# A change to a kernel

A Trainium2 kernel in raw Bass. Each change is traced through the code before it is run; then its result is given, and at the end why.

## The inputs

From the reference program:

~~~python
kernel_name = 'mk_gnn_ffn_d2_gnn_r32_637e79'
~~~

The reference program's inputs, by name, type and shape:

~~~text
x: float32 [3125, 256]
src: int32 [53125]
dst: int32 [53125]
L0_gnn_W: float32 [256, 256]
L0_gnn_att_src: float32 [4, 64]
L0_gnn_att_dst: float32 [4, 64]
L0_gnn_bias: float32 [256]
L0_ffn_W_gat: float32 [256, 16]
L0_ffn_att_src: float32 [4, 4]
L0_ffn_att_dst: float32 [4, 4]
L0_ffn_b_gat: float32 [16]
L0_ffn_ln_gamma: float32 [16]
L0_ffn_ln_beta: float32 [16]
L0_ffn_W1: float32 [4, 256, 512]
L0_ffn_b1: float32 [4, 512]
L0_ffn_W2: float32 [4, 512, 256]
L0_ffn_b2: float32 [4, 256]
L0_ffn_edge_index: int32 [2, 32768]
L1_gnn_W_in: float32 [256, 256]
L1_gnn_b_in: float32 [256]
L1_gnn_W_agg: float32 [3, 256, 256]
L1_gnn_W_self: float32 [3, 256, 256]
L1_gnn_b_hid: float32 [3, 256]
L1_gnn_W_out: float32 [256, 256]
L1_gnn_b_out: float32 [256]
L1_ffn_router_w: float32 [8, 256]
L1_ffn_w1: float32 [8, 256, 256]
L1_ffn_b1: float32 [8, 256]
L1_ffn_w2: float32 [8, 256, 256]
L1_ffn_b2: float32 [8, 256]
~~~

## The kernel

This version passes the check below. Parts that the changes do not touch are left out, as marked.

~~~python
import numpy as np
import concourse.bass as bass
from concourse import mybir
from contextlib import ExitStack, contextmanager
FP32 = mybir.dt.float32
F32R = mybir.dt.float32r
FP16 = mybir.dt.float16
BF16 = mybir.dt.bfloat16
I32 = mybir.dt.int32
ALU = mybir.AluOpType
ACT = mybir.ActivationFunctionType
AX = mybir.AxisListType.X
# ... lines 13 to 16 left out
HEADS = 4
# ... lines 18 to 20 left out
C2 = E2 // 128
# ... lines 22 to 28 left out
CHUNKS = 7
# ... lines 30 to 34 left out
W1, W2 = 512, 256
# ... lines 36 to 44 left out
SLOT = 5 * 500
# ... lines 46 to 54 left out
class Chain:
    def __init__(self, eng, sem):
        self.eng, self.sem, self.base, self.k = eng, sem, 0, 0
    def __call__(self, ins):
        self.need(self.mark(ins))
    def mark(self, ins):
        ins.then_inc(self.sem, 1)
        self.k += 1
        return self.k
    def need(self, k):
        self.eng.wait_ge(self.sem, self.base + k)
    @contextmanager
    def loop(self, turns, per):
        base, k = self.base, self.k
        with self.eng.Fori(0, turns) as i:
            self.base, self.k = base + (i * per + k), 0
            yield i
            assert self.k == per, (self.k, per)
        self.base, self.k = base, k + turns * per
def build_model(nc, x, src, dst, gat_W, gat_as, gat_ad, gat_b, rt_W, rt_as, rt_ad, rt_b, rt_gamma, rt_beta,
                f0_W1, f0_b1, f0_W2, f0_b2, rt_edges, gn_Win, gn_bin, gn_Wagg, gn_Wself, gn_bhid, gn_Wout,
                gn_bout, f1_router, f1_W1, f1_b1, f1_W2, f1_b2, out):
    ctx = ExitStack()
    with ctx:
        def sb(name, shape, dt=FP32):
            return ctx.enter_context(nc.sbuf_tensor(name, shape, dt))
        def shared(name, floats, *groups):
            def bytes_of(sh, dt):
                return -(-(2 if dt in (FP16, BF16) else 4) * int(np.prod(sh[1:])) // 32) * 32
            size = -(-4 * floats // 32) * 32
            with nc.sbuf_tensor(name, [128, size // 4], FP32) as first:
                pass
            out = [first]
            for n, group in enumerate(groups):
                stack = ctx if n == len(groups) - 1 else ExitStack()
                out.append([stack.enter_context(nc.sbuf_tensor(k, sh, dt)) for k, sh, dt in group])
                rest = size - sum(bytes_of(sh, dt) for _, sh, dt in group)
                assert rest >= 0, (name, n, rest)
# ... lines 93 to 112 left out
        X = RA[0:P, RA0 // 2:RA0 // 2 + T * D].rearrange("p (t d) -> p t d", d=D)
# ... lines 114 to 117 left out
        at = 0
        def below(n):
            nonlocal at
            at += n
            assert at <= RA0 // 2
            return RA[:, at - n:at]
        s16 = below(3 * T * 16)[0:P].rearrange("p (k t c) -> p k t c", k=3, t=T)
        at = 0
# ... lines 126 to 128 left out
        VR, (V,), (_, FW, ring2, V2, V2a, tab2, onehot2, onehot2f, virt2, virt2s), (_, _, gates0_T, b2_0), (XT, *piece, Z_lo, Wagg), (XT_hi, FW1, W1_hi, W1_lo, hh1_all, b2_1) = shared(
# ... lines 130 to 139 left out
        AM, (am, a32), (am2, RT), (hh_all,), (Z_hi,), (XT_lo,) = shared(
            "AM", 6500,
# ... lines 142 to 146 left out
        SC, (_, onehot1), (row1, Eh, EA, O, XC), (row2, R0, R1), (RD, scaled), (gates1_T,), (_, xn_s, xT_s) = shared(
# ... lines 148 to 159 left out
        idx2 = sb("idx2", [128, 2, 128], I32)
        val2 = sb("val2", [128, 2, 128], FP16)
# ... lines 162 to 168 left out
        ident = sb("ident", [128, 128])
# ... lines 170 to 172 left out
        before = sb("before", [128, 128])
# ... lines 174 to 176 left out
        const = sb("const", [128, 16])
        bits_i = sb("bits_i", [128, 8], I32)
        turn_sign = sb("turn_sign", [128, 8])
# ... lines 180 to 184 left out
        group2 = sb("group2", [128, 32])
        needed1 = sb("needed1", [128, 8], I32)
        needed2 = sb("needed2", [128, 8], I32)
# ... lines 188 to 190 left out
        event2 = sb("event2", [128, 32])
# ... lines 192 to 201 left out
        def carver(big):
            at = 0
            def take(n, dt=FP32):
                nonlocal at
                n += n % 2
                at += n
                assert at <= big.shape[1], at
                part = big[:, at - n:at]
                return part if dt == FP32 else part.bitcast(dt)
            return take
        take = carver(VR)
        zsrc = take(ZW)
        e_src, e_dst = take(C1, I32), take(C1, I32)
        pos_i = take(W1, I32)
        junk = take(T * D)[0:P].rearrange("p (t d) -> p t d", d=D)
        W264 = take(2 * 264)[:, 0:2 * 264].rearrange("p (k n) -> p k n", k=2)
# ... lines 218 to 227 stand in the diff
            s["t"] = [take(W) for _ in range(8)]
# ... lines 229 to 234 stand in the diff
        product = [take(J * HEADS * 65)[0:P, 0:J * HEADS * 65].rearrange("p (t h c) -> p t h c", t=J, h=HEADS) for _ in range(2)]
        e_src2, e_dst2 = take(W2, I32), take(W2, I32)
        rows_T = take(P)[0:HEADS * T, 0:P]
        virt = SC[0:32, 4136 + T * 32:4136 + T * 32 + HEADS * 260 + HEADS]
        F = SC[0:P, 4050:4050 + T * 40].rearrange("p (t h c) -> p t h c", h=HEADS, c=10)
        A_all = SC[0:P, 5100:5100 + T * 20].rearrange("p (t c) -> p t c", c=20)
# ... lines 241 to 249 stand in the diff
        hh1 = hh1_all[:, :].rearrange("p (u m n) -> p u m n", u=2, m=2)
        hidden = (hh, hh1)
        gates_T = (gates0_T, gates1_T)
# ... lines 253 to 256 left out
        bank = [ctx.enter_context(nc.psum_tensor(f"bank{k}", [128, 512], FP32)) for k in range(8)]
        ld_x = sem("ld_x")
        ld_gat = sem("ld_gat")
        ld_edges = sem("ld_edges")
        ld_edges2 = sem("ld_edges2")
# ... lines 262 to 274 left out
        dve_chain = sem("dve_chain")
# ... lines 276 to 280 left out
        NORM = [{k: sem(f"{k}_{i}") for k in names} for i, names in enumerate((("tr", "xT", "h", "hev"), ("xn", "tr", "xT", "h", "hev"), ("xn", "tr", "xT"), ("xn", "tr", "xT", "h", "hev")))]
# ... lines 282 to 285 left out
        asked = sem("asked")
        turned = sem("turned")
# ... lines 288 to 296 left out
        virt_ev = sem("virt_ev")
# ... lines 298 to 300 left out
        cells2_rdy = sem("cells2_rdy")
# ... lines 302 to 370 left out
        assert NZ1 * 2 * 128 * ZW == ACELLS and NZP * 128 * 1750 == PCELLS
# ... lines 372 to 389 left out
        def _(sp):
            def spread(to, of, landed):
                sp.dma_start(to[0:SPREAD], of[0:SPREAD]).then_inc(landed, 16)
                sp.dma_start(to[SPREAD:P], of[SPREAD:P]).then_inc(landed, 16)
            wk = "(k p) n -> p k n"
            sp.wait_ge(idx_mem, 2)
# ... lines 396 to 408 stand in the diff
            sp.dma_start(zeros, zsrc).then_inc(z_row, 16)
            sp.dma_start(W16[:, :, :], rt_W.rearrange(wk, p=128)).then_inc(ld_rt, 16)
            for k, a in enumerate((rt_as, rt_ad)):
                sp.dma_start(row16[:, k, :], a.rearrange("h c -> (h c)").partition_broadcast(P)).then_inc(ld_rt, 16)
            for k, a in enumerate((rt_b, rt_gamma, rt_beta)):
# ... lines 414 to 429 left out
            sp.wait_ge(virt_ev, HEADS + 1)
# ... lines 431 to 468 left out
            def zero_counts(a, b):
                cz = counts[0:PCELLS, 0].rearrange("(k p n) -> k p n", p=128, n=1750)
                for k in range(a, b):
# ... lines 472 to 478 stand in the diff
            for m in range(3):
                load_row(m)
# ... lines 481 to 514 left out
            sp.wait_ge(virt_ev, HEADS + 3)
# ... lines 516 to 528 left out
            def load_group2(c, i):
# ... lines 530 to 535 left out
                to = ring2[:, q % 6 * SLOT:q % 6 * SLOT + SLOT].rearrange("p (s n) -> p s n", s=5)
                sp.dma_start(to[:, :, 0:n], chunk_of(cells2, c)[:, 5 * i:5 * i + 5, 0:n]).then_inc(ld_a[q % 6], 16)
            def arrived2(c):
                sp.wait_ge(landed2, sp.value_load(needed2[0:1, c:c + 1], min_val=1, max_val=128))
# ... lines 540 to 570 left out
            sp.sem_inc(gn_mm, 1)
# ... lines 572 to 586 left out
        def _(pool):
# ... lines 588 to 590 left out
            pool.memset(ident[:, :], 0.0).then_inc(consts, 1)
# ... lines 592 to 597 left out
            pool.affine_select(out=ident[:, :], in_=ident[:, :], compare_op=ALU.not_equal, fill=1.0, base=0,
                               pattern=[[-1, 128]], channel_multiplier=1).then_inc(consts, 1)
            pool.affine_select(out=lower[:, :], in_=ones[:, :], compare_op=ALU.is_gt, fill=0.0, base=0,
                               pattern=[[-1, 128]], channel_multiplier=1).then_inc(consts, 1)
            pool.affine_select(out=tie[:, :, :], in_=tie[:, :, :], compare_op=ALU.is_gt, fill=0.0, base=0,
                               pattern=[[1, 8], [-1, 8]], channel_multiplier=0).then_inc(consts, 1)
            pool.affine_select(out=before[:, :], in_=before[:, :], compare_op=ALU.not_equal, fill=1.0, base=1,
                               pattern=[[-1, 128]], channel_multiplier=1).then_inc(consts, 1)
            pool.affine_select(out=behind[:, :], in_=behind[:, :], compare_op=ALU.not_equal, fill=1.0, base=-1,
# ... lines 607 to 610 left out
            pool.iota(pos_i, pattern=[[1, W1]], base=0, channel_multiplier=W1).then_inc(consts, 1)
            for to, rows, first in ((idx1, 4 * ROWS1, ACELLS), (idx2, 2 * 128, ACELLS), (idxp, 4 * ROWS1, PCELLS)):
                pool.iota(to[:, :, :].rearrange("p a r -> p (a r)"), pattern=[[128, rows]], base=first + 1, channel_multiplier=1).then_inc(consts, 1)
            pool.wait_ge(ld_gat, 64)
            parts = watt.rearrange("p k (h c) -> p k h c", c=64)
            for k, row in enumerate((row_as, row_ad)):
                pool.tensor_tensor(watt, W264[:, :, 0:D], row.unsqueeze(1).to_broadcast([128, 2, D]), ALU.mult).then_inc(att_steps, 1)
                pool.wait_ge(att_steps, 7 * k + 1)
                for i in range(5):
                    half = 32 >> i
                    pool.tensor_tensor(parts[:, :, :, 0:half], parts[:, :, :, 0:half], parts[:, :, :, half:2 * half], ALU.add).then_inc(att_steps, 1)
                    pool.wait_ge(att_steps, 7 * k + 2 + i)
                pool.tensor_tensor(W264[:, :, D + HEADS * k:D + HEADS * k + HEADS], parts[:, :, :, 0], parts[:, :, :, 1], ALU.add).then_inc(att_steps, 1)
                pool.wait_ge(att_steps, 7 * k + 7)
            pool.sem_inc(att_rdy, 1)
            def scatter(cells, at, number, done):
                pool.indirect_dma_start(
                    out=cells, out_offset=bass.IndirectOffsetOnAxis(ap=at, axis=0),
                    in_=number, in_offset=None).then_inc(done, 16)
            def settled(done, n, r, landed):
                pool.wait_ge(done[r % 3], 16 * n * (r // 3 + 1))
                pool.sem_inc(landed, 1)
# ... lines 633 to 642 left out
            pool.wait_ge(cells2_rdy, 1)
            for r in range(128):
                for a in range(2):
                    scatter(cells2, idx2[:, a, r:r + 1], val2[:, a, r:r + 1], sc2[r % 3])
# ... lines 647 to 662 left out
            pool.sem_inc(x_lo, 2)
# ... lines 664 to 674 left out
        def _(pe):
            mm = pe.matmul
            pe.wait_ge(consts, 15)
            def turn(n, of, W, by):
                pe.wait_ge(asked, n)
# ... lines 680 to 688 stand in the diff
                for n in range(a, b):
                    pe.wait_ge(mean0, n + 1)
                    if n >= 2:
                        pe.wait_ge(NORM[0]["xT"], n - 1)
                    for k in range(2):
                        last = pe.transpose(bank[n % 2][:, k * P:(k + 1) * P], X[:, n, k * 128:(k + 1) * 128], ident[0:P, 0:P])
                    last.then_inc(NORM[0]["tr"], 1)
                    if n:
                        first_product(n - 1)
                    if n == T - 1:
                        first_product(n)
# ... lines 700 to 706 left out
            def edges_of(n, s, W):
                pe.wait_ge(asked, n)
                mm(bank[4][:, 0:1], before[:, :], s["keys"][:, W:W + 1], start=True, stop=True)
                mm(bank[4][:, 1:2], behind[:, :], s["keys"][:, 1:2], start=True, stop=True).then_inc(turned, 1)
            def over_all(n, to, of):
                pe.wait_ge(asked, n)
                mm(to, ones[:, :], of, start=True, stop=True).then_inc(turned, 1)
            def turn_two(n, of, W):
                pe.wait_ge(asked, n)
                for k, t in enumerate(of):
                    for a in range(W // 128):
# ... lines 718 to 736 stand in the diff
            over_all(n + 3, bank[4][:, 0:8], scr128[1][:, 0:8])
            turn_two(n + 4, (s["t"][0], s["t"][1]), W1)
            over_all(n + 5, bank[4][:, 0:32], scr128[0][:, 0:32])
            turn_two(n + 6, (s["t"][0], s["t"][1]), W1)
# ... lines 741 to 746 stand in the diff
                    if h < HEADS:
                        last = mm(bank[h][0:32, 0:260], onehot1[0:P, t, :], V[0:P, t, h, :], start=t == 0, stop=t == T - 1)
# ... lines 749 to 766 stand in the diff
                s, n = order_of(c)[i], tiles_of(c)
                pe.wait_ge(cv_rdy, k + 1)
# ... lines 769 to 784 left out
            for m in range(CHUNKS * HEADS):
# ... lines 786 to 793 left out
                assert not rest
            def tiles(i, product=None, done=None):
                s = NORM[i]
                pe.sem_inc(s["tr"], 5)
                if product:
                    pe.sem_inc(s["h"], 2)
                with pe.Fori(0, G) as g:
                    def turn(j):
                        n = g * J + j
                        pe.wait_ge(s["xn"], n + 1)
                        pe.wait_ge(s["xT"], free(n, j))
                        for k in range(2):
                            last = pe.transpose(bank[j % 2][:, k * P:(k + 1) * P], xn_s[:, j, k * 128:(k + 1) * 128], ident[0:P, 0:P])
                        last.then_inc(s["tr"], 1)
# ... lines 808 to 812 left out
                    for j in range(J):
                        turn(j)
# ... lines 815 to 818 left out
            def with_weights(w, width):
                def product(j):
                    for k in range(2):
                        last = mm(bank[2 + j % 2][0:P, 0:width], xT_s[:, j % 2, k, :], w[:, k, :], start=k == 0, stop=k == 1)
                    return last
# ... lines 824 to 830 stand in the diff
            for t in range(T):
                last = mm(bank[7][0:16, 0:128], onehot2[0:P, t, :], V2[0:P, t, :, :].rearrange("p h c -> p (h c)"), start=t == 0, stop=t == T - 1)
# ... lines 833 to 839 left out
            def turn_back(c):
                n = tiles_of(c)
                pe.wait_ge(r_ev, 2 * c + 2)
                for d in range(n):
# ... lines 844 to 846 left out
                    pe.transpose(bank[4 + k % 2][0:P, 0:128], R0[:, d * P:(d + 1) * P], ident[:, :])
                    pe.transpose(bank[4 + k % 2][0:P, 128:192], R1[:, d * P:(d + 1) * P], ident[0:64, 0:64]).then_inc(r_tr, 1)
# ... lines 849 to 865 left out
            def experts(i, n_e, n_m, products, w2):
                s = EX[i]
                for t in range(T):
                    last = pe.transpose(bank[t // 4][0:n_e, (t % 4) * P:(t % 4 + 1) * P], gates[:, t, 0:n_e], ident[0:P, 0:P])
# ... lines 870 to 878 left out
                with pe.Fori(0, G) as g:
                    def up(e):
                        for m in range(n_m):
# ... lines 882 to 884 left out
                            for lo, width, bk in ((0, 3 * P, a), (3 * P, 2 * P, a + 1)):
                                width += width % 2
                                terms = [(w, x, k) for w, x in products for k in range(2)]
                                for n, (w, x, k) in enumerate(terms):
# ... lines 889 to 925 left out
            pe.sem_inc(pc_free, KQ - 1)
            pe.sem_inc(ag_mm, 1)
# ... lines 928 to 931 left out
            with pe.Fori(0, 3) as l:
# ... lines 933 to 940 left out
                pe.sem_inc(pe_steps, 1)
                with pe.Fori(0, NG) as g:
# ... lines 943 to 954 left out
                    pe.sem_inc(pe_steps, 1)
# ... lines 956 to 978 left out
                    FW1[:, 4096:8192].rearrange("p (e k n) -> p e k n", e=8, k=2))
        @block.scalar
# ... lines 981 to 986 stand in the diff
            for n in range(T):
                last = fn(junk[:, n, :], X[:, n, :], ACT.Copy, accum_out=ln[:, 0, n:n + 1])
# ... lines 989 to 1020 left out
            def tiles(i, wide=None, store=None, also=None):
                s = NORM[i]
                act.sem_inc(s["xT"], 2)
                if store:
                    act.sem_inc(s["hev"], 2)
                with act.Fori(0, G) as g:
                    def copy(j):
# ... lines 1028 to 1034 left out
                        if wide:
                            last = fn(wide(n), got, ACT.Copy)
# ... lines 1037 to 1039 left out
                    def take(j):
                        n = g * J + j
                        act.wait_ge(s["h"], n + 3)
                        store(j, n).then_inc(s["hev"], 1)
                    for j in range(J):
                        copy(j)
                        if store and j:
                            take(j - 1)
                    if store:
                        take(J - 1)
# ... lines 1050 to 1064 left out
            for h in range(HEADS):
                fn(virt[0:32, 260 * h:260 * h + 260], bank[h][0:32, 0:260], ACT.Copy).then_inc(virt_ev, 1)
            fn(virt[0:32, 1040:1044], bank[4][0:32, 0:HEADS], ACT.Copy).then_inc(virt_ev, 1)
# ... lines 1068 to 1118 left out
            tiles(1, wide=lambda n: tmajor[:, :, n, :],
# ... lines 1120 to 1126 left out
            fn(virt2[:, 128:192], bank[5][0:16, 0:64], ACT.Copy).then_inc(virt_ev, 1)
            act.wait_ge(virt_mm, HEADS + 3)
            fn(virt2s[:, :], bank[4][0:16, 0:HEADS], ACT.Copy).then_inc(virt_ev, 1)
# ... lines 1130 to 1146 left out
            def experts(i, n_e, n_m):
# ... lines 1148 to 1152 left out
                act.sem_inc(s["act"], 2)
# ... lines 1154 to 1172 left out
            tiles(2, wide=lambda n: tmajor[:, :, n, :])
            act.wait_ge(ld_gn, LD_GN)
            act.sem_inc(in_ev, 1)
# ... lines 1176 to 1180 left out
            for c in range(CHUNKS):
                if c:
                    act.wait_ge(deg_mm, c)
                for d in range(tiles_of(c)):
                    last = fn(diagt[:, d, :], ident[0:P, 0:P], ACT.Copy, scale=rdeg[:, TILES * c + d:TILES * c + d + 1])
                last.then_inc(deg_dg, 1)
            act.sem_inc(gn_rel, 1)
# ... lines 1188 to 1198 left out
            tiles(3, wide=lambda n: tmajor_hi[:, :, n, :], also=x_lo,
# ... lines 1200 to 1202 left out
            act.wait_ge(ld_f1, LD_F1)
            experts(1, 8, 2)
        @block.vector
# ... lines 1206 to 1223 stand in the diff
                step(ts(a, a, -ROUND, None, ALU.add))
            def node(n, p):
                step(ts(p, n, -12.0, 1.0 / T, ALU.add, ALU.mult))
                step(ts(p, p, ROUND, None, ALU.add))
                step(ts(p, p, -ROUND, None, ALU.add))
            def keys_of(s, source, target, C, to):
                n, p, m, q, c = (s["t"][k][:, 0:C] for k in range(5))
                dve.tensor_copy(n, source)
                step(dve.tensor_copy(m, target))
                ts(p, n, -12.0, 1.0 / T, ALU.add, ALU.mult)
                step(ts(q, m, -12.0, 1.0 / T, ALU.add, ALU.mult))
                ts(p, p, ROUND, None, ALU.add)
                step(ts(q, q, ROUND, None, ALU.add))
                ts(p, p, -ROUND, None, ALU.add)
                step(ts(q, q, -ROUND, None, ALU.add))
                stt(n, p, -24.9921875, n, ALU.mult, ALU.add)
                step(stt(m, q, -float(T), m, ALU.mult, ALU.add))
                step(ts(c, m, -1.5, 1.0 / TILES, ALU.add, ALU.mult))
                step(ts(c, c, ROUND, None, ALU.add))
                step(ts(c, c, -ROUND, None, ALU.add))
                step(stt(m, m, float(P), q, ALU.mult, ALU.add))
                step(stt(m, c, float(CS - TILES * P), m, ALU.mult, ALU.add))
                step(stt(to, n, 65536.0, m, ALU.mult, ALU.add))
# ... lines 1247 to 1295 stand in the diff
                    ts(bits_i[:, q:q + 1], consts_i[:, 0:1], q, 1, ALU.logical_shift_right, ALU.bitwise_and)
                ts(consts_i[:, 1:2], consts_i[:, 0:1], 2, None, ALU.logical_shift_right)
                step(ts(consts_i[:, 2:3], consts_i[:, 0:1], 3, None, ALU.logical_shift_right))
                dve.tensor_copy(turn_sign[:, :], bits_i[:, :])
                step(dve.tensor_copy(const[:, 0:3], consts_i[:, 0:3]))
                step(ts(ends[:, :], turn_sign[:, :], -2.0, 1.0, ALU.mult, ALU.add))
                dve.tensor_copy(turn_sign[:, 0:1], ends[:, 0:1])
                tt(turn_sign[:, 1:7], ends[:, 0:6], ends[:, 1:7], ALU.mult)
                step(dve.tensor_copy(turn_sign[:, 7:8], ends[:, 6:7]))
                for q in range(1, 8):
                    last = ts(turns[q - 1], ident[:, :], turn_sign[:, q:q + 1], None, ALU.mult)
                step(last)
            def numbers():
                c = lambda k: const[:, k:k + 1]
                ts(ends[:, :], ends_i[:, :], float(CS), None, ALU.mult)
                dve.tensor_copy(slot_row[:, :], slots_i[:, :])
                dve.tensor_copy(ident16[:, :], ident[:, :])
                dve.tensor_copy(sort1["pos"], pos_i)
# ... lines 1314 to 1316 left out
                step(ts(c(8), c(0), -float(W2), None, ALU.mult))
                tt(c(4), c(4), c(3), ALU.add)
                step(ts(c(9), c(8), 2.0, None, ALU.mult))
                step(ts(group1[:, :], sort1["pos"][:, 0:32], c(9), None, ALU.add))
                ts(group2[:, :], group1[:, :], c(2), None, ALU.is_equal)
                step(ts(group1[:, :], group1[:, :], c(1), None, ALU.is_equal))
                for r in sort1["run"]:
# ... lines 1324 to 1329 stand in the diff
            def factors_in(n):
                dve.wait_ge(top_mm, 2 * n + 2)
                top = cast([P, T, HEADS], bank[5][0:P, 0:HEADS], 1)
                tt(heads(2), heads(0), top, ALU.subtract)
# ... lines 1334 to 1347 stand in the diff
                    step(tt(ln[:, 4, :], ln[:, 4, :], ln[:, 3, :], ALU.add))
                    ts(hb[:, :, :, 64], cast([P, T, HEADS], ln[:, 4, :], 2), 0.5, None, ALU.mult)
                    step(dve.reciprocal(ln[:, 6, :], ln[:, 4, :]))
                    step(ts(ln[:, 5, :], ln[:, 6, :], 2.0, None, ALU.mult))
# ... lines 1352 to 1363 stand in the diff
                    dve.wait_ge(f_out, 1)
                    ts(heads(8), heads(7), -1.0, None, ALU.mult)
                    step(tt(heads(3), heads(5), cast([P, T, HEADS], ln[:, 5, :], 2), ALU.mult))
                    step(tt(heads(2), heads(3), heads(4), ALU.mult))
# ... lines 1368 to 1374 stand in the diff
                step(ts(ch, hi, -(CROWS - 1) / 2, 1.0 / CROWS, ALU.add, ALU.mult))
                step(ts(ch, ch, ROUND, None, ALU.add))
                step(ts(ch, ch, -ROUND, None, ALU.add))
                step(stt(row_of, ch, -float(CROWS), hi, ALU.mult, ALU.add))
                answered()
                tt(s["keys"][:, 0:1], bank[4][:, 0:1], ident[:, 0:1], ALU.subtract)
                step(tt(s["keys"][:, W + 1:W + 2], bank[4][:, 1:2], ident[:, 127:128], ALU.subtract))
                step(tt(s["differs"], s["keys"][:, 1:W + 2], s["keys"][:, 0:W + 1], ALU.not_equal))
                of, to = s["run"]
                step(tt(of[:, W // 2:], pos, s["differs"][:, 0:W], ALU.mult))
                d = 1
                while d < W:
                    step(tt(to[:, W // 2:], of[:, W // 2:], of[:, W // 2 - d:W // 2 - d + W], ALU.max))
                    of, to, d = to, of, 2 * d
                run = of[:, W // 2:]
                ask(ts(scr[0], ident[:, :], run[:, W - 1:W], None, ALU.mult))
                ask(ts(scr[1][:, 0:8], ends[:, :], s["keys"][:, 1:2], None, ALU.is_gt))
                answered()
                earlier = s["t"][0][:, 0:128]
                step(tt(earlier, bank[5][:, 0:128], lower[:, :], ALU.mult))
                step(dve.tensor_reduce(s["carry"][:, 0:1], earlier, AX, ALU.max))
                answered()
                ts(needed, bank[4][:, 0:8], 1.0, None, ALU.max)
                cnt, fl, rem, ev, end = s["a"], s["b"], s["ta"], s["tb"], s["t"][6]
                step(stt(cnt, run, s["carry"][:, 0:1], pos, ALU.max, ALU.subtract))
# ... lines 1400 to 1406 left out
                stt(end, K, float(ACELLS), s["differs"][:, 1:W + 1], ALU.is_lt, ALU.mult)
                step(stt(ev, K, float(ACELLS), fl, ALU.is_lt, ALU.mult))
                tt(fl, end, ev, ALU.is_gt)
# ... lines 1410 to 1412 left out
                ask(tt(s["t"][0], fl, rem, ALU.add))
                step(stt(ev, row_of, 1.0, ev, ALU.add, ALU.mult))
                step(dve.tensor_reduce(s["carry"][:, 0:1], ev, AX, ALU.max))
                ask(ts(scr[0][:, 0:32], group, s["carry"][:, 0:1], None, ALU.mult))
                answered()
                placed(s, W, idx, val, rows)
            def placed(s, W, idx, val, rows):
                dve.wait_ge(consts, 18)
                a = W // 128
                cell, number = (bank[6 + k][:, 0:W].rearrange("p (a r) -> p a r", r=128)[:, :, 0:rows] for k in range(2))
                none = s["b"].rearrange("p (a r) -> p a r", r=128)[:, :, 0:rows]
                step(stt(none, cell, 0.0, idx, ALU.is_equal, ALU.mult))
                stt(idx, cell, -1.0, none, ALU.add, ALU.add)
                step(dve.tensor_copy(val, number))
# ... lines 1427 to 1434 stand in the diff
            K, (hi, ch, row_of, col), end, cnt = s["keys"][:, 1:W1 + 1], (s["t"][k] for k in (2, 3, 4, 5)), s["t"][6], s["a"]
            f = s["t"][7]
# ... lines 1437 to 1448 left out
            tt(f, cnt, end, ALU.mult)
            answered()
            step(tt(onehot1[0:P], cast([P, T, 32], bank[4][0:P, 0:32], 1), cast([P, T, 32], slot_row[0:P, :], 2), ALU.is_equal))
            ask(stt(s["t"][0], col, 1.0, end, ALU.add, ALU.mult))
# ... lines 1453 to 1464 stand in the diff
            def product_of(g, k):
                tiles = slice(g * J, g * J + J)
# ... lines 1467 to 1473 left out
            for g in range(G):
                product_of(g, 1)
                last = step.mark(remainder(g, 0))
                if g + 1 < G:
                    step.need(last)
                    product_of(g + 1, 0)
                last = remainder(g, 1)
                if g + 1 < G:
# ... lines 1482 to 1498 stand in the diff
                        dve.wait_ge(ld_a[(5 * c + i) % 6], 16 * uses(5 * c + i))
                else:
# ... lines 1501 to 1517 left out
            def output(m):
# ... lines 1519 to 1536 left out
                rows = XC[:, :, :] if c < CHUNKS - 1 else X[:, T - 1:T, :]
                to = rows[:, :, 64 * h:64 * h + 64]
                last = stt(to, got, 0.0, to, ALU.max, ALU.add)
# ... lines 1540 to 1543 left out
                for d in range(n):
                    last = dve.bn_stats(stats[:, TILES * c + d, :], rows[:, d, :])
# ... lines 1546 to 1605 left out
            dve.tensor_tensor(onehot2[0:P], cast([P, T, SLOTS2], event2[0:P, 0:SLOTS2], 1), slots, ALU.is_equal)
            dve.tensor_tensor(onehot2f[0:P], cast([P, T, SLOTS2], event2[0:P, 0:SLOTS2], 1), slots, ALU.is_equal)
            dve.wait_ge(NORM[1]["hev"], T + 2)
            dve.wait_ge(ld_rt, 16 * 6)
            for k in range(2):
                step(tt(s16[:, 1, :, :], s16[:, 0, :, :], cast([P, T, 16], row16[:, k, :], 1), ALU.mult))
# ... lines 1612 to 1617 stand in the diff
            own2 = tab2[:, :, 0:20].rearrange("p t (h c) -> p t h c", c=5)
            dve.tensor_copy(own2[:, :, :, 4], heads(5))
# ... lines 1620 to 1694 left out
            dve.sem_inc(gate_rdy, 1)
            def experts(i, n_e):
                s = EX[i]
                dve.sem_inc(s["acc"], 2)
                dve.sem_inc(s["added"], 2)
# ... lines 1700 to 1717 left out
            dve.sem_inc(f0_done, 1)
# ... lines 1719 to 1727 left out
            dve.sem_inc(rdeg_rdy, 1)
            dve.sem_inc(gn_sum, 1)
            dve.sem_inc(ag_read, 1)
            dve.sem_inc(z_ev, 2)
            with step.loop(3, NG) as l:
# ... lines 1733 to 1735 left out
                with step.loop(NG, 1) as g:
# ... lines 1737 to 1743 left out
                    dve.sem_inc(ag_read, 1)
# ... lines 1745 to 1748 left out
            dve.sem_inc(o_acc, 2)
# ... lines 1750 to 1780 left out
            dve.sem_inc(gate1_rdy, 1)
            experts(1, 8)
            dve.sem_inc(all_done, 1)
# ... lines 1784 to 1806 left out
~~~

## The check

Each version is built for the chip and then run in the instruction-level simulator with its race detector on. The run must end, and the outputs must be finite and agree with the reference within bounds. A version can fail by a data race, a semaphore race, a deadlock, NaN or inf, wrong values, a read of memory that it has not written, or a refusal by the build. The simulator fills memory that was never written with NaN and refuses most reads of bytes that still belong to an earlier tile.

## Change 1, to the kernel above

~~~diff
--- before.py
+++ after.py
@@ -218,10 +218,17 @@
         row_as, row_ad, watt = take(D), take(D), take(2 * D).rearrange("p (k n) -> p k n", k=2)
         xT_0 = take(2 * 2 * P).rearrange("p (s k n) -> p s k n", s=2, k=2)
         asd = take(T * 8)[0:P].rearrange("p (t c) -> p t c", c=8)
-        def sorting(take, W):
+        def sorting(take, W, wide=None):
             names = ("a", "b", "ta", "tb")
             s = {k: take(W) for k in names}
             s["keys"] = take(W + 2)
+            s["half"] = take(W // 2)
+            if wide:
+                s["run"] = [r[:, 0:W // 2 + W] for r in wide["run"]]
+                s["differs"] = wide["differs"][:, 0:W + 1]
+                s["t"] = [t[:, 0:W] for t in wide["t"]]
+                s["carry"] = wide["carry"]
+                return s
             s["run"] = [take(W // 2 + W) for _ in range(2)]
             s["pos"] = take(W)
             s["differs"] = take(W + 1)[:, 0:W + 1]
@@ -229,6 +236,7 @@
             s["carry"] = take(2)
             return s
         sort1 = sorting(take, W1)
+        sort2 = sorting(take, W2, sort1)
         scr128 = [take(128) for _ in range(2)]
         take = carver(SC)
         turns = [take(128) for _ in range(7)]
@@ -241,9 +249,6 @@
         rows_T2 = SC[0:HEADS * T, 5100:5100 + P]
         rows2_of = SC[0:P, 5400:5400 + HEADS * T]
         hb = AM[0:P, 0:T * 260].rearrange("p (t h c) -> p t h c", h=HEADS, c=65)
-        take = carver(AM)
-        sort2 = sorting(take, W2)
-        scr128_2 = [take(128) for _ in range(2)]
         pos2 = RA[:, 4000:4000 + W2]
         xt_flat = XT[:, :, :].rearrange("p k n -> p (k n)")
         hh = hh_all[:, :].rearrange("p (u m n) -> p u m n", u=2, m=4)
@@ -396,13 +401,14 @@
             for e, a in ((e_src, src), (e_dst, dst)):
                 sp.dma_start(e[0:127, 0:C1], a[0:127 * C1].rearrange("(p c) -> p c", c=C1)).then_inc(ld_edges, 16)
                 sp.dma_start(e[127:128, 0:E1 - 127 * C1], a[127 * C1:E1].rearrange("(o c) -> o c", o=1)).then_inc(ld_edges, 16)
+            for k, e in enumerate((e_src2, e_dst2)):
+                sp.dma_start(e, rt_edges[k, :].rearrange("(p c) -> p c", c=C2)).then_inc(ld_edges2, 16)
             sp.dma_start(W264[:, :, 0:D], gat_W.rearrange(wk, p=128)).then_inc(ld_gat, 16)
             sp.dma_start(row_as, gat_as.rearrange("h c -> (h c)").partition_broadcast(128)).then_inc(ld_gat, 16)
             sp.dma_start(row_ad, gat_ad.rearrange("h c -> (h c)").partition_broadcast(128)).then_inc(ld_gat, 16)
             sp.dma_start(row_b[:, :], gat_b.partition_broadcast(P)).then_inc(ld_gat, 16)
-            for k, e in enumerate((e_src2, e_dst2)):
-                sp.dma_start(e, rt_edges[k, :].rearrange("(p c) -> p c", c=C2)).then_inc(ld_edges2, 16)
             sp.wait_ge(idx_mem, 3)
+            sp.wait_ge(ld_x, 32)
             cells_z = [c[0:ACELLS, 0].rearrange("(k p n) -> k p n", p=128, n=2 * ZW) for c in (cells1, cells2)]
             for k in range(NZ1):
                 sp.dma_start(cells_z[0][k], zsrc.bitcast(FP16)).then_inc(z_cells1, 16)
@@ -472,7 +478,6 @@
                     sp.dma_start(cz[k], zeros[:, 0:1750]).then_inc(z_counts, 16)
             sp.wait_ge(v_rdy, 1)
             sp.wait_ge(cells1_rdy, 1)
-            sp.wait_ge(cells2_rdy, 1)
             sp.wait_ge(ld_virt, 64)
             sp.wait_ge(rows_st, 16)
             load_xc(0)
@@ -680,9 +685,10 @@
                 for a in range(W // 128):
                     last = mm(bank[6 + n % 2][:, a * 128:(a + 1) * 128], of[:, a * 128:(a + 1) * 128], by, start=True, stop=True)
                 last.then_inc(turned, 1)
-            def top(n):
+            def top_columns(n):
                 pe.wait_ge(top_in, 2 * n + 1)
                 pe.transpose(bank[4][0:HEADS, 0:P], amax[:, 0, :], ident[0:P, 0:P]).then_inc(top_mm, 1)
+            def top_rows(n):
                 pe.wait_ge(top_in, 2 * n + 2)
                 mm(bank[5][0:P, 0:HEADS], ones[0:HEADS, 0:P], amax[0:HEADS, 1, :], start=True, stop=True).then_inc(top_mm, 1)
             def first_tiles(a, b):
@@ -718,19 +724,28 @@
                         last = mm(bank[6 + k][:, a * 128:(a + 1) * 128], t[:, a * 128:(a + 1) * 128], ident[:, :], start=True, stop=True)
                 last.then_inc(turned, 1)
             pe.wait_ge(att_rdy, 1)
-            n = 0
-            parts = {1: (0, 16), 2: (16, 20), 3: (20, 25)}
+            first_tiles(0, 16)
+            turn(1, sort2["a"], W2, turns[0])
+            n = 1
             for q in range(1, 8):
-                if q in parts:
-                    first_tiles(*parts[q])
-                turn(n + 1, sort1["a"], W1, turns[q - 1])
+                turn(n + 1, sort2["ta"], W2, ident[:, :])
+                turn(n + 2, sort1["a"], W1, turns[q - 1])
+                if q == 4:
+                    top_rows(0)
                 if q == 5:
-                    top(0)
-                if q == 6:
                     pe.wait_ge(rows_in, 1)
                     pe.transpose(bank[3][0:HEADS * T, 0:P], product[0][:, 0:2, :, :].rearrange("p t h c -> p (t h c)")[:, 0:HEADS * T], ident[0:P, 0:P]).then_inc(rows_mm, 1)
-                turn(n + 2, sort1["ta"], W1, ident[:, :])
-                n += 2
+                turn(n + 3, sort1["ta"], W1, ident[:, :])
+                n += 3
+                if q < 7:
+                    turn(n + 1, sort2["a"], W2, turns[q])
+                    n += 1
+                if q == 1:
+                    first_tiles(16, 20)
+                if q == 2:
+                    first_tiles(20, 25)
+                if q == 3:
+                    top_columns(0)
             s = sort1
             edges_of(n + 1, s, W1)
             over_all(n + 2, bank[5][:, 0:128], scr128[0])
@@ -741,6 +756,12 @@
             pe.wait_ge(asked, n + 7)
             pe.transpose(bank[5][0:1, 0:128], largest[:, 0:1], ident[:, :]).then_inc(turned, 1)
             n += 7
+            s = sort2
+            edges_of(n + 1, s, W2)
+            over_all(n + 2, bank[5][:, 0:128], scr128[0])
+            over_all(n + 3, bank[4][:, 0:8], scr128[1][:, 0:8])
+            turn_two(n + 4, (s["t"][0], s["t"][1]), W2)
+            over_all(n + 5, bank[4][:, 0:32], scr128[0][:, 0:32])
             pe.wait_ge(v_rdy, 1)
             for h in range(HEADS + 1):
                 for t in range(T):
@@ -749,18 +770,6 @@
                     else:
                         last = mm(bank[h][0:32, 0:HEADS], onehot1[0:P, t, :].bitcast(FP32), below_s[0:P, t, :], start=t == 0, stop=t == T - 1)
                 last.then_inc(virt_mm, 1)
-            for q in range(1, 8):
-                turn(n + 1, sort2["a"], W2, turns[q - 1])
-                turn(n + 2, sort2["ta"], W2, ident[:, :])
-                n += 2
-            s = sort2
-            pe.wait_ge(virt_ev, HEADS + 1)
-            edges_of(n + 1, s, W2)
-            over_all(n + 2, bank[5][:, 0:128], scr128_2[0])
-            over_all(n + 3, bank[4][:, 0:8], scr128_2[1][:, 0:8])
-            turn_two(n + 4, (s["t"][0], s["t"][1]), W2)
-            over_all(n + 5, bank[4][:, 0:32], scr128_2[0][:, 0:32])
-            n += 5
             pe.wait_ge(ld_virt, 64)
             def x_step(r, i):
                 c, k = r // 2, 25 * r + i
@@ -824,7 +833,8 @@
                 return product
             pe.wait_ge(ld_rt, 16 * 6)
             tiles(1, with_weights(W16, 16))
-            top(1)
+            top_columns(1)
+            top_rows(1)
             pe.wait_ge(rows_in, 2)
             pe.transpose(bank[6][0:HEADS * T, 0:P], rows2_of, ident[0:P, 0:P]).then_inc(rows_mm, 1)
             pe.wait_ge(virt2_in, 1)
@@ -981,6 +991,8 @@
         def _(act):
             fn = act.activation
             in_x = x.rearrange("(p t) d -> p t d", t=T)
+            act.wait_ge(ld_edges, 64)
+            act.wait_ge(ld_edges2, 32)
             for a, b in ((0, SPREAD), (SPREAD, P)):
                 act.dma_start(X[a:b], in_x[a:b]).then_inc(ld_x, 16)
             act.wait_ge(ld_x, 32)
@@ -1206,18 +1218,19 @@
         def _(dve):
             step = Chain(dve, dve_chain)
             tt, ts, stt = dve.tensor_tensor, dve.tensor_scalar, dve.scalar_tensor_tensor
-            served = 0
+            requests = served = 0
             def cast(shape, a, axis):
                 return a.unsqueeze(axis).to_broadcast(shape)
             def heads(k):
                 return small[:, k, :, :]
             def ask(ins):
+                nonlocal requests
+                requests += 1
                 ins.then_inc(asked, 1)
             def answered():
                 nonlocal served
                 served += 1
                 dve.wait_ge(turned, served)
-                return served
             def whole(a, shift, scale):
                 step(ts(a, a, shift, scale, ALU.add, ALU.mult))
                 step(ts(a, a, ROUND, None, ALU.add))
@@ -1247,49 +1260,57 @@
             def pairs(a, j):
                 v = a.rearrange("p (g two j) -> p g two j", two=2, j=j)
                 return v[:, :, 0, :], v[:, :, 1, :]
-            def compare(to, of, j, done, half=None):
+            def compare(s, to, of, j, half=None):
+                if s["mark"]:
+                    step.need(s["mark"])
                 (low, high), (a, b) = pairs(to, j), pairs(of, j)
                 if half is not None:
                     half = half.rearrange("p (g j) -> p g j", j=j)
                     step(dve.tensor_copy(half, a))
                     a = half
                 tt(low, a, b, ALU.min)
-                done(tt(high, a, b, ALU.max))
-            def first_run(s, W, LW, at):
-                def flip(a, k):
-                    if k < LW:
-                        size = 4 << (k - 1)
-                        v = a.rearrange("p (g c) -> p g c", c=size)
-                        v = v[:, :, 2:4] if k == 1 else v[:, :, size // 4:3 * size // 4]
-                        step(ts(v, v, -1.0, None, ALU.mult))
-                    else:
-                        ts(a[:, 0:W // 2], a[:, 0:W // 2], turn_sign[:, 0:1], None, ALU.mult)
-                        step(ts(a[:, W // 2:W], a[:, W // 2:W], turn_sign[:, 0:1], -1.0, ALU.mult, ALU.mult))
-                for k in range(1, LW + 1):
-                    if k == LW and W == W1:
-                        signs()
-                    flip(s[at], k)
-                    for j in range(k - 1, -1, -1):
-                        to = "a" if at == "b" else "b"
-                        compare(s[to], s[at], 1 << j, ask if k == LW and j == 0 else step)
-                        at = to
-                assert at == "a"
-            def turned_runs(s, W, LW, fill):
-                for q in range(1, 8):
-                    fill(q, 0)
-                    of = bank[6 + answered() % 2][:, 0:W]
-                    for i in range(q):
-                        to = s["ta" if (q - 1 - i) % 2 == 0 else "tb"]
-                        compare(to, of, 1 << (q - 1 - i), ask if i == q - 1 else step, None if i else s["t"][5][:, 0:W // 2])
-                        of = to
-                    fill(q, 1)
-                    of = bank[6 + answered() % 2][:, 0:W]
-                    for i in range(LW):
-                        to = s["a" if (LW - 1 - i) % 2 == 0 else "b"]
-                        if q == 7 and i == LW - 1:
-                            to = s["keys"][:, 1:W + 1]
-                        compare(to, of, 1 << (LW - 1 - i), ask if i == LW - 1 else step, None if i else s["t"][5][:, 0:W // 2])
-                        of = to
+                return tt(high, a, b, ALU.max)
+            def kept(s, ins):
+                s["mark"] = step.mark(ins)
+            def wanted(s, ins):
+                nonlocal requests
+                requests += 1
+                ins.then_inc(asked, 1)
+                s["mark"], s["request"] = None, requests
+            def turned_to(s, W):
+                dve.wait_ge(turned, s["request"])
+                return bank[6 + s["request"] % 2][:, 0:W]
+            def flip(s, W, LW, k):
+                a = s[s["at"]]
+                if s["mark"]:
+                    step.need(s["mark"])
+                if k < LW:
+                    size = 4 << (k - 1)
+                    v = a.rearrange("p (g c) -> p g c", c=size)
+                    v = v[:, :, 2:4] if k == 1 else v[:, :, size // 4:3 * size // 4]
+                    kept(s, ts(v, v, -1.0, None, ALU.mult))
+                else:
+                    ts(a[:, 0:W // 2], a[:, 0:W // 2], turn_sign[:, 0:1], None, ALU.mult)
+                    kept(s, ts(a[:, W // 2:W], a[:, W // 2:W], turn_sign[:, 0:1], -1.0, ALU.mult, ALU.mult))
+            def first_rows(s, j, last=False):
+                to = "a" if s["at"] == "b" else "b"
+                (wanted if last else kept)(s, compare(s, s[to], s[s["at"]], 1 << j))
+                s["at"] = to
+            def columns(s, W, q, i):
+                of = s["tb" if (q - i) % 2 == 0 else "ta"] if i else turned_to(s, W)
+                to = s["ta" if (q - 1 - i) % 2 == 0 else "tb"]
+                (wanted if i == q - 1 else kept)(s, compare(s, to, of, 1 << (q - 1 - i), None if i else s["half"]))
+            def rows(s, W, LW, q, i):
+                of = s["b" if (LW - i) % 2 == 0 else "a"] if i else turned_to(s, W)
+                to = s["a" if (LW - 1 - i) % 2 == 0 else "b"]
+                end = i == LW - 1
+                if end and q == 7:
+                    to = s["keys"][:, 1:W + 1]
+                ins = compare(s, to, of, 1 << (LW - 1 - i), None if i else s["half"])
+                if end and q < 7:
+                    wanted(s, ins)
+                else:
+                    kept(s, ins)
             def signs():
                 dve.wait_ge(consts, 15)
                 for q in range(8):
@@ -1324,6 +1345,7 @@
                     dve.memset(r[:, 0:W1 // 2], 0.0)
             def top_in_of(n):
                 dve.tensor_reduce(amax[:, 0, :], heads(0).rearrange("p t h -> p h t"), AX, ALU.max).then_inc(top_in, 1)
+            def top_over(n):
                 dve.wait_ge(top_mm, 2 * n + 1)
                 step(dve.tensor_reduce(lone[0:HEADS, 0:1], bank[4][0:HEADS, 0:P], AX, ALU.max))
                 ts(amax[0:HEADS, 1, :], ident[0:HEADS, 0:HEADS], lone[0:HEADS, 0:1], None, ALU.mult).then_inc(top_in, 1)
@@ -1334,14 +1356,14 @@
                 step(tt(heads(3), heads(1), top, ALU.add))
                 step(ts(heads(8), heads(3), 0.0, None, ALU.max))
                 ts(heads(3), heads(3), 0.0, None, ALU.min).then_inc(f_in, 1)
-            def fill1(q, half):
+            def beside(q, half):
                 at = (q, half)
-                if at == (1, 0):
+                if at == (1, 1):
                     numbers()
-                if at == (4, 0):
+                if at == (3, 1):
                     dve.wait_ge(squares0, 1)
                     ts(ln[:, 2, :], ln[:, 2, :], 1.0 / D, 1e-5, ALU.mult, ALU.add).then_inc(ln_var, 1)
-                if at == (4, 1):
+                if at == (4, 0):
                     dve.wait_ge(ln_std, 1)
                     step(dve.reciprocal(ln[:, 4, :], ln[:, 3, :]))
                     step(tt(ln[:, 4, :], ln[:, 4, :], ln[:, 2, :], ALU.mult))
@@ -1352,12 +1374,13 @@
                     dve.wait_ge(NORM[0]["hev"], T)
                     tt(heads(0), asd[:, :, 0:HEADS], cast([P, T, HEADS], ln[:, 5, :], 2), ALU.mult)
                     step(tt(heads(1), asd[:, :, HEADS:8], cast([P, T, HEADS], ln[:, 5, :], 2), ALU.mult))
-                if at == (5, 0):
                     ts(below_s[0:P], heads(0), -1.0, None, ALU.mult)
                     top_in_of(0)
+                if at == (4, 1):
+                    top_over(0)
+                if at == (5, 0):
+                    factors_in(0)
                 if at == (5, 1):
-                    factors_in(0)
-                if at == (6, 0):
                     flat = product[0].rearrange("p t h c -> p (t h c)")[:, 0:HEADS * T].rearrange("p (h t) -> p h t", h=HEADS)
                     dve.tensor_copy(flat, heads(1).rearrange("p t h -> p h t")).then_inc(rows_in, 1)
                 if at == (6, 1):
@@ -1368,7 +1391,10 @@
             def counted(s, W, pos, row, group, scr, idx, val, rows, needed, virtual):
                 K = s["keys"][:, 1:W + 1]
                 hi, ch, row_of, col = (s["t"][k] for k in (2, 3, 4, 5))
-                dve.wait_ge(asked, served + 1)
+                nonlocal requests
+                step.need(s["mark"])
+                dve.sem_inc(asked, 1)
+                requests += 1
                 step(ts(hi, K, -249.0, 1.0 / 512, ALU.add, ALU.mult))
                 step(ts(hi, hi, ROUND, None, ALU.add))
                 step(ts(hi, hi, -ROUND, None, ALU.add))
@@ -1427,8 +1453,37 @@
             dve.wait_ge(ld_edges, 64)
             keys_of(sort1, e_src, e_dst, C1, sort1["b"][:, 0:C1])
             step(dve.memset(sort1["b"][:, C1:W1], PAD))
-            first_run(sort1, W1, 9, "b")
-            turned_runs(sort1, W1, 9, fill1)
+            dve.wait_ge(ld_edges2, 32)
+            keys_of(sort2, e_src2, e_dst2, W2, sort2["a"])
+            for s, at in ((sort1, "b"), (sort2, "a")):
+                s["at"], s["mark"] = at, None
+            for k in range(1, 9):
+                if k == 8:
+                    signs()
+                flip(sort1, W1, 9, k)
+                flip(sort2, W2, 8, k)
+                for j in range(k - 1, -1, -1):
+                    first_rows(sort1, j)
+                    first_rows(sort2, j, k == 8 and j == 0)
+            flip(sort1, W1, 9, 9)
+            for q in range(1, 8):
+                beside(q, 0)
+                for i in range(9):
+                    if 2 <= i < 2 + q:
+                        columns(sort2, W2, q, i - 2)
+                    if q == 1:
+                        first_rows(sort1, 8 - i, i == 8)
+                    else:
+                        rows(sort1, W1, 9, q - 1, i)
+                beside(q, 1)
+                late = min(3, 8 - q)
+                for i in range(8):
+                    if late <= i < late + q:
+                        columns(sort1, W1, q, i - late)
+                    rows(sort2, W2, 8, q, i)
+            for i in range(9):
+                rows(sort1, W1, 9, 7, i)
+            served = requests
             counted(sort1, W1, sort1["pos"], None, group1[:, :], scr128, idx1[:, :, :], val1[:, :, :], ROWS1, needed1[:, :], const[:, 4:5])
             dve.sem_inc(cells1_rdy, 2)
             s = sort1
@@ -1453,12 +1508,16 @@
             ask(dve.tensor_reduce(largest[:, 0:1], f, AX, ALU.max))
             step(dve.tensor_reduce(extra[:, :], onehot1[0:P].bitcast(FP32), AX, ALU.add))
             step(ts(extra[:, :], extra[:, :], float(CAP), None, ALU.mult))
-            ts(pos2, s["pos"][:, 0:W2], const[:, 8:9], None, ALU.add)
+            step(ts(pos2, s["pos"][:, 0:W2], const[:, 8:9], None, ALU.add))
             answered()
             placed(s, W1, idxp[:, :, :], valp[:, :, :], ROWS1)
             dve.sem_inc(counts_rdy, 1)
             answered()
             step(dve.tensor_reduce(flag[0:1, 0:1], bank[5][0:1, 0:128], AX, ALU.max))
+            counted(sort2, W2, pos2, None, group2[:, :], scr128, idx2[:, :, :], val2[:, :, :], 128, needed2[:, :], const[:, 5:6])
+            dve.sem_inc(cells2_rdy, 1)
+            answered()
+            step(dve.tensor_copy(event2[:, :], bank[4][:, 0:32]))
             dve.sem_inc(scratch_free, 1)
             dve.wait_ge(z_cells1, 16 * NZ1)
             dve.wait_ge(z_row, 16)
@@ -1482,17 +1541,6 @@
                     step(last)
                 else:
                     last.then_inc(v_rdy, 1)
-            s = sort2
-            for r in s["run"]:
-                dve.memset(r[:, 0:W2 // 2], 0.0)
-            dve.wait_ge(ld_edges2, 32)
-            keys_of(s, e_src2, e_dst2, W2, s["a"])
-            first_run(s, W2, 8, "a")
-            turned_runs(s, W2, 8, lambda q, half: None)
-            counted(s, W2, pos2, None, group2[:, :], scr128_2, idx2[:, :, :], val2[:, :, :], 128, needed2[:, :], const[:, 5:6])
-            answered()
-            step(dve.tensor_copy(event2[:, :], bank[4][:, 0:32]))
-            dve.sem_inc(cells2_rdy, 2)
             def diagonal(c):
                 if c < CHUNKS - 1:
                     for i in sorted({order_of(c).index(TILES * c + d) // 5 for d in range(TILES)}):
@@ -1612,6 +1660,7 @@
                 step(dve.tensor_reduce(heads(k), s16[:, 1, :, :].rearrange("p t (h c) -> p t h c", c=4), AX, ALU.add))
             ts(below_s[0:P], heads(0), -1.0, None, ALU.mult)
             top_in_of(1)
+            top_over(1)
             dve.tensor_copy(rows2_of.rearrange("p (h t) -> p h t", h=HEADS), heads(1).rearrange("p t h -> p h t")).then_inc(rows_in, 1)
             factors_in(1)
             dve.wait_ge(f_out, 2)
~~~

### Trace

1. The diff, in order.
- `sorting` gains `half` and a `wide` form. `sort2` moves from AM into VR and shares `run`, `differs`, `t` and `carry` with `sort1`. `scr128_2` goes.
- SP: the `e_src2`/`e_dst2` loads move up, and a `ld_x` >= 32 wait is added. The SP wait on `cells2_rdy` goes.
- PE: `top` is split into `top_columns`/`top_rows`. The turns of both sorts are interleaved on banks 6 and 7, and the sort2 tail follows the sort1 tail, using banks 4 and 5.
- ACT: waits on `ld_edges` 64 and `ld_edges2` 32 come before the X load.
- DVE: `compare` loses its `done` callback. `kept`, `wanted`, `turned_to`, `flip`, `first_rows`, `columns` and `rows` replace `first_run`/`turned_runs`. `fill1` becomes `beside` with shifted slots. `counted` uses `sem_inc(asked, 1)`. The main sequence is rewritten, and `cells2_rdy` is raised by 1 instead of 2.

2. Loads. Does the new ACT wait close a cycle? SP issues the four edge DMAs (64) and both edge2 DMAs (32) before `sp.wait_ge(ld_x, 32)`. ACT then issues the X load and raises `ld_x` by 32. The only printed SP waits ahead of it are on `idx_mem`; the lines that raise it are left out. No printed line makes a cycle here.

3. Request numbers. Prologue: `first_rows(sort2, j, k == 8 and j == 0)` makes request 1. PE has `turn(1, sort2["a"], W2, turns[0])`.
- q=1: `columns(sort2)` at i=2 makes request 2, `first_rows(sort1, 0, True)` at i=8 makes 3, `columns(sort1)` at i=3 of the second half makes 4, and `rows(sort2)` at i=7 makes 5. PE serves sort2 ta, sort1 a, sort1 ta, sort2 a as 2, 3, 4, 5.
- q=4: requests 14 (sort2 ta, i=5), 15 (sort1 a, i=8), 16 (sort1 ta, i=6), 17 (sort2 a, i=7). PE is the same.
- q=7: late=1. Requests 26 and 27 both fall at i=8, with `columns` issued first, and 28 falls at i=7. `rows(sort2)` is kept. PE reaches n=1+24+3=28, and `served = requests` is 28. The numbers agree.

4. PSUM reuse. Can PE overwrite a bank that DVE still reads? Bank 7 takes 1, 3, 5, 7. Request 3 comes at i=8, after `columns` has read request 1 at i=2. Request 5 comes at i=7, after request 3 was read at i=late=3. Bank 6 takes 2, 4, 6. Request 2 is read at i=0 of the second half and 4 is asked at i=3; 4 is read at i=0 of q=2 and 6 is asked at i=3. Each ask rides on a later instruction of the DVE queue, which the Trainium skill (PSUM page) calls strict FIFO. Closed.

5. The factor work. `top_columns(0)` follows turn 13 on PE and waits `top_in` 1, which DVE raises in `beside(4, 0)`, after request 13 was issued. `top_rows(0)` follows turns 14 and 15 and waits `top_in` 2, raised in `beside(4, 1)` after those requests. `factors_in(0)` in `beside(5, 0)` waits `top_mm` 2, which `top_rows` raises before turn 16. The rows transpose after turns 18 and 19 waits `rows_in` 1 from `beside(5, 1)`. No cycle.

6. First runs. sort1 starts at "b" and makes 45 compares, so it ends at "a". sort2 starts at "a" and makes 36, ending at "a". `first_rows` always writes the other buffer, then flips `s["at"]`. `step.need(s["mark"])` stands before each compare, so the preceding write has finished. Sound.

7. Buffers in `rows`. The removed code carried the source by `of = to`. The new code computes it:
`of = s["b" if (LW - i) % 2 == 0 else "a"] if i else turned_to(s, W)`
`to = s["a" if (LW - 1 - i) % 2 == 0 else "b"]`
Does `of` at i name what i-1 wrote? First trips for sort2, LW=8, q=1:
- i=0: source is bank 6; to: 7 is odd, so "b".
- i=1: of: 7 is odd, so "a"; to: 6 is even, so "a".
- i=2: of: 6 is even, so "b"; to: 5 is odd, so "b".
- i=7: of: 1 is odd, so "a"; to: 0 is even, so "a".
At i=1 the source should be "b", the result of i=0. It is "a", the same buffer as the target. For sort1, LW=9: i=0 writes "a"; i=1 has of = "b" (8 even) and to = "b" (7 odd). The same mismatch holds at every i >= 1. At q=7 the last trip writes `keys`, but its source is "a", whereas i=LW-2 wrote "b".

8. Same test on `columns`: `of = s["tb" if (q - i) % 2 == 0 else "ta"]`, `to = s["ta" if (q - 1 - i) % 2 == 0 else "tb"]`. q=1 has only i=0, so it is right. q=2: i=0 writes "tb" (1 odd); i=1 reads "ta" (1 odd) and writes "ta" (0 even). q=7, i=1: reads "tb" (6 even), writes "tb" (5 odd), while i=0 wrote "ta". Also inverted.

9. What an in-place compare does. For i >= 1, `half` is None, so `compare` issues
`tt(low, a, b, ALU.min)`
`return tt(high, a, b, ALU.max)`
with `low` and `a` the same bytes and `high` and `b` the same bytes. The second instruction reads `a`, which the first has just written. Nothing waits between them: `step.need(s["mark"])` stands only before the first, and the mark is made after the second. The Trainium skill's VectorE page says that the pipeline drain does not make a same-engine read-after-write safe, and names a semaphore among the things that remove the stale read. This is therefore an unordered write and read of the same SBUF bytes. Earliest place: q=1, second half, i=1, `rows(sort2, W2, 8, 1, 1)`, with j = 1 << 6 = 64 and buffer "a".

10. Could that be harmless? The access patterns are identical in shape and stride, so the overlap is the full half of the buffer. In the preceding trip i=0, `low`/`high` are in "b" while the sources are `half` and the bank, so no such overlap exists. In the removed code, source and target always differed. The hazard is new and occurs on every schedule.

11. The PE side of the same buffer: PE read sort2 "a" for turn 1, and DVE passed `turned` >= 1 before writing "a" again. No cross-engine race precedes the one in step 9.

12. Values. Even with ordered access, the result of the transposed bank is dropped after i=0 and `max(min(a,b), b)` gives b, so the sort loses elements. Keys, and everything placed by them, would be wrong. That comes later than the first unordered pair.

13. Remaining places. `run` for sort2 uses columns 0:384. Its zero prefix 0:128 lies in the 0:256 that `numbers()` clears, and sort1 writes only from 256 on. `counted(sort2)` follows sort1's use of `t` and `keys`. The new `step` on `pos2` orders its read. `cells2_rdy` at 1 satisfies the printed Pool wait. VR's capacity stands in lines left out, so that sum cannot be formed, though the carver asserts it.

14. Weighing. The inverted parity in `rows` is certain and first met in the second half of q=1. It shows as a same-engine read of bytes just written with no wait, ahead of any comparison of outputs. Wrong values would follow if the detector let it through. The forecast is a data race on VectorE in SBUF.

Verdict before the run: it fails with a data race (chance of passing: 3 in 100).

### Result

The version failed with a data race.

~~~text
RaceCondition: Single-core race (core 0)
READ(VR) without proper synchronization with prior op WRITE(VR) which is DVE instruction #259, but this READ is only synchronized with DVE instructions through #258.
Prior Instruction I-16284 : DVE TensorTensor wait:S[dve_chain]>=131 out=[dt.float32@VR_set+21266:[[26000, 128], [128, 2], [1, 64]]] in=[dt.float32@VR_set+21266:[[26000, 128], [128, 2], [1, 64]], dt.float32@VR_set+21330:[[26000, 128], [128, 2], [1, 64]]] op=AluOpType.min 
Current Instruction I-16285 : DVE TensorTensor out=[dt.float32@VR_set+21330:[[26000, 128], [128, 2], [1, 64]]] in=[dt.float32@VR_set+21266:[[26000, 128], [128, 2], [1, 64]], dt.float32@VR_set+21330:[[26000, 128], [128, 2], [1, 64]]] op=AluOpType.max  update:S[dve_chain]++1
~~~

## Trying a fix

Steps 7 to 9 found it: instructions I-16284 and I-16285 are the min and max of one in-place `compare`, with width 64 at VR offsets 21266 and 21330, and no `dve_chain` wait between. Each source must name the previous trip's target; step 8's `columns` needs the same swap.

~~~diff
--- before.py
+++ after.py
@@ -1298,9 +1298,9 @@
                 s["at"] = to
             def columns(s, W, q, i):
-                of = s["tb" if (q - i) % 2 == 0 else "ta"] if i else turned_to(s, W)
+                of = s["ta" if (q - i) % 2 == 0 else "tb"] if i else turned_to(s, W)
                 to = s["ta" if (q - 1 - i) % 2 == 0 else "tb"]
                 (wanted if i == q - 1 else kept)(s, compare(s, to, of, 1 << (q - 1 - i), None if i else s["half"]))
             def rows(s, W, LW, q, i):
-                of = s["b" if (LW - i) % 2 == 0 else "a"] if i else turned_to(s, W)
+                of = s["a" if (LW - i) % 2 == 0 else "b"] if i else turned_to(s, W)
                 to = s["a" if (LW - 1 - i) % 2 == 0 else "b"]
                 end = i == LW - 1
~~~

Putting i-1 into either target formula now gives the source at i, so every compare alternates buffers and the last row trip reads "b" into `keys`. No semaphore count or space changes. Requests run to 28, then 35 and 40 on both engines, and the shared run prefix stays zero. The remaining risk is a hidden second fault in left-out lines, such as the reuse of SC or VR after `scratch_free`. Chance of passing: 83 in 100.

The patched version passed the check.

The run confirms the forecast: source and target now differ on every trip after the first, and no second fault showed in the simulator (the patched version was not run on a chip). The patch cures the fault with no added wait and gives up no part of the change. Step 8's place in `columns` is mended too, but no run tested either hunk alone. The doubt about left-out lines was named as a doubt.

## Why change 1 failed

The rule that decides the case is that a wait covers an instruction of a compute engine only if the increment waited for is made by it, by a later one on its queue, or by another engine after a wait that covers it. Here the only increment of the pair sits on the max, so nothing covers the min when the max starts. The Trainium skill's VectorE page says that a same-engine read-after-write without a semaphore can be stale. Before the change, `of = to` kept source and target apart, so the max never read what the min had written.

A chip would be harmed. Even fully ordered, trips after the first read a buffer that the trip before did not write, and where they run in place `max(min(a, b), b)` is b. The wrong values follow from the code.

The trace in hindsight. The forecast was right. Steps 7 and 9 decided it: the recount of `of` and `to`, then the in-place `compare` with j = 64, which the printed pattern bears out. That the message shows q = 1 is likely, since it prints no q.

Step 12 is too broad where it says that the result of the transposed bank is dropped after i=0. In `rows` for sort2 (LW = 8), trip 0 writes "b" and the output is "a", so it is dropped. For sort1 (LW = 9), trip 0 writes "a", and the even trips rework "a" in place up to the output. `columns` likewise keeps it in "ta" when q is odd. The in-place max still loses elements, so wrong values follow all the same; they were not run.

Step 1 gives the sort2 tail banks 4 and 5 only, but its `turn_two` also writes banks 6 and 7; the forecast does not rest on this.

The failing version was built before it ran, so the carver's assertion over VR's capacity already held there. The patched version, which alters only the two `of` lines, ran to its end, and that settles the doubt over the new ACT wait for the simulator only. Step 2 (`idx_mem`) and step 13 (VR's size) touched left-out lines, and both said so.

To carry over. When a loop that carried its ping-pong source by `of = to` is rewritten to compute source and target from an index, evaluate both at trip i-1 and trip i. Where the source and the target of one trip coincide, look for a second instruction that reads what the first just overwrote.
